# Two routed expert feed-forward passes around multi-head causal attention

A Trainium2 kernel in raw Bass, and a series of changes to it. Each change is traced through the code, then its result is given.

The kernel handles 2048 rows as 16 tiles of 128 in four groups: a feed-forward pass with routed experts, causal attention, then a second feed-forward pass whose first three groups overlap the attention. Each engine runs its own instruction stream, and the strings in `ORDER`, `PLAN` and `EARLY_POOL` fix the order of most of the steps. TensorE writes products into the eight banks of `ps`, ScalarE and VectorE read them, and GpSimd works on SBUF only, for layer-norm scales, row scaling and expert sums. Semaphores that mostly count groups or tiles order every hand-over between the engines. Buffers such as `pair`, `quad` and `base` have two halves used in turn, so a writer waits for the reader of the use before last.

## The inputs

The reference program's inputs, by name, type and shape:

~~~text
L0_attn_x: float32 [1, 2048, 128]
L0_attn_wq: float32 [128, 128]
L0_attn_w_down: float32 [128, 64]
L0_attn_wk_up: float32 [64, 128]
L0_attn_wv_up: float32 [64, 128]
L0_attn_wo: float32 [128, 128]
L0_ffn_in_proj_w: float32 [384, 128]
L0_ffn_in_proj_b: float32 [384]
L0_ffn_out_proj_w: float32 [128, 128]
L0_ffn_out_proj_b: float32 [128]
L0_ffn_ln1_g: float32 [128]
L0_ffn_ln1_b: float32 [128]
L0_ffn_ln2_g: float32 [128]
L0_ffn_ln2_b: float32 [128]
L0_ffn_wg: float32 [128, 8]
L0_ffn_w1: float32 [8, 128, 512]
L0_ffn_b1: float32 [8, 512]
L0_ffn_w2: float32 [8, 512, 128]
L0_ffn_b2: float32 [8, 128]
~~~

## The kernel

This version passes the check below. Parts that the changes do not touch are left out, as marked.

~~~python
from contextlib import ExitStack
from dataclasses import dataclass
import numpy as np
import concourse.bass as bass
from concourse import mybir
from concourse.alu_op_type import AluOpType as ALU
ACT = mybir.ActivationFunctionType
AX = mybir.AxisListType.X
F32 = mybir.dt.float32
BF16 = mybir.dt.bfloat16
I32 = mybir.dt.int32
P = 128
D = 128
S = 2048
T = S // P
G = 4
GT = T // G
GW = GT * P
E = 8
FF = 512
FC = FF // P
CAP = S // E
H = 16
HD = D // H
NG = 4
GH = H // NG
PAGE = 32
PAGES = S // PAGE
EPS = 1e-5
SCALE = float(HD) ** -0.5
SAFE = 40.0
TINY = 1e-37
MASKED = -1e30
Q_PIECE = (2, 0, 0, 0, 1, 1)
K_PIECE = (0, 1, 0, 2, 0, 1)
HALF = P // 2
HALF_GW = GW // 2
PAIRS = H // 2
SHIFT_ROW = len(Q_PIECE) * HD
MASK_ROW = SHIFT_ROW + 3
PER_TILE = P // PAGE
USED = MASK_ROW + GT * (PER_TILE - 1)
VW = HD + 1
VC = 32
assert USED <= HALF
def score_units(c):
    whole = [(0, 1), (2, 3)]
    units = []
    for j in range(GT * c):
        units.append([[[(h, j, GW * c, GW, 0)] for h in pair] for pair in whole])
    j, q = GT * c, GW * c
    units.append([[[(h, j, q, 4 * P, 0)] for h in pair] for pair in whole])
    units.append([[[(h, j + 1, q + P, 3 * P, 0), (h, j + 3, q + 3 * P, P, 3 * P)] for h in pair] for pair in whole])
    units.append([[[(h, j + 2, q + 2 * P, 2 * P, 0), (h + 2, j + 2, q + 2 * P, 2 * P, 2 * P)] for h in (0, 1)]])
    return units
BLOCKS = [(c, g) for c in range(G) for g in range(NG)]
GROUPS = [(k, group) for k, (c, _) in enumerate(BLOCKS) for group in score_units(c)]
UNITS = [(k, m, banks) for m, (k, group) in enumerate(GROUPS) for banks in group]
FIRST_UNIT = [min(n for n, unit in enumerate(UNITS) if unit[1] == m) for m in range(len(GROUPS))]
LAST_UNIT = [max(n for n, unit in enumerate(UNITS) if unit[1] == m) for m in range(len(GROUPS))]
LAST_GROUP = [max(m for m, group in enumerate(GROUPS) if group[0] == k) for k in range(len(BLOCKS))]
TRIED = LAST_GROUP[NG - 1]
SLOTS = 3
PB = 8
OB = 2
AHEAD = SLOTS + 2
# ... lines 67 to 76 left out
TE = GT * E
EARLY = G - 1
PLAN = {
# ... lines 80 to 84 left out
EARLY_AT = [(min(m for m in range(len(GROUPS)) if GROUPS[m][0] == k) + int(word.split("@")[1]),
             (word[0], int(word[1:].split("@")[0]))) for k in PLAN for word in PLAN[k].split()]
EARLY_PE = [(m, step) for m, step in EARLY_AT if step[0] not in "SZ"]
EARLY_BANK = {step: 7 - GROUPS[m][0] % OB for m, step in EARLY_PE}
LAST_EARLY = {GROUPS[m][0]: step for m, step in EARLY_PE}
EXP_AFTER = {LAST_UNIT[m] + AHEAD + 1: i for m, (step, i) in EARLY_PE if step == "L"}
EARLY_POOL = ("X0 B0 P0 M0 C0 X1 B1 E0 P1 M1 C1 E1 E2 E3 Z0 V0 F0 X2 B2 E4 E5 P2 M2 C2 E6 E7 Z1 V1 F1 "
              "E8 E9 E10 E11 Z2 V2 F2")
ORDER = (
    {
        "pe": "A0 W0 A1 P0 P1 D0 C0 D1 D2 L0 A2 C1 P2 R0 A3 D3 P3 K0 D4 L1 D5 D6 D7 R1 H0 K1 C2 C3 B0 E0 E1 L2 "
              "E2 E3 B1 R2 E4 E5 K2 E6 E7 L3 B2 E8 E9 R3 E10 E11 K3 E12 E13 B3 E14 T0 E15 "
              "J0 J1 Q0 Q1 T1 N0 V0 J2 N1 J3 T2 Q2 Q3 J4 V1 N2 J5 Q4 T3 N3 J6 V2 Q5 N4 J7 Q6 N5 Q7 N6 V3 N7",
        "act": "A0 A1 M0 M1 C0 L0 A2 C1 A3 D0 K0 M2 L1 M3 D1 K1 C2 C3 E0 E1 E2 L2 E3 E4 E5 K2 V0 E6 E7 L3 S0 E8 E9 E10 E11 K3 E12 V1 E13 E14 T0 E15 V2 S1 G0 G1 T1 I0 S2 Y0 T2 I1 G2 G3 U0 Y1 S3 I2 T3 G4 I3 U1 G5 Y2 I4 I5 G6 U2 G7 I6 Y3 I7 U3",
        "dve": "10 X0 X1 W0 X2 P0 P1 X3 L0 R0 P2 K0 P3 L1 R1 D0 K1 H0 B0 E0 E1 L2 E2 R2 E3 K2 Z0 B1 E4 E5 F0 L3 E6 E7 R3 B2 E8 E9 K3 Z1 E10 E11 B3 E12 F1 E13 Z2 E14 E15 J0 J1 F2 I0 U0 I1 Z3 J2 U1 J3 F3 J4 Y0 Y1 I2 U2 I3 J5 U3 Y2 J6 Y3 U4 I4 I5 J7 U5 Y4 Y5 I6 U6 I7 U7 Y6 Y7",
        "pool": "X0 X1 X2 P0 P1 X3 D0 B0 B1 B2 B3 P2 P3 C0 C1 E0 E1 C2 E2 E3 Z0 C3 E4 E5 F0 E6 E7 E8 E9 Z1 E10 E11 E12 E13 Z2 "
                "F1 E14 E15 F2 Z3 F3",
    },
    {
        "pe": "O3 A3 P3 C3 L3 R3 K3 B3 E12 E13 E14 E15",
        "act": "A3 M3 C3 L3 K3 E12 E13 E14 E15",
        "dve": "O3 X3 P3 L3 R3 K3 B3 E12 E13 E14 E15 Z3 F3",
        "pool": "X3 P3 C3 B3 E12 E13 E14 E15 Z3",
    },
)
START_WORK = 20
IDLE_WORK = {"C0": (12, 0), "O3": (0, 9), "A3": (0, 3), "P3": (0, 2), "C3": (0, 26), "L3": (0, 4), "R3": (0, 7),
             "K3": (0, 2), "B3": (0, 1)}
def steps(n, engine):
    return [(word[0], int(word[1:])) for word in ORDER[n][engine].split()]
def build(nc, a, out):
    with ExitStack() as ctx:
        def sb(name, shape, dt=F32):
            return ctx.enter_context(nc.sbuf_tensor(name, shape, dt))
        def sem(name):
            return ctx.enter_context(nc.semaphore(name))
        ps = ctx.enter_context(nc.psum_tensor("ps", [P, 8, 512], F32))
# ... lines 122 to 133 left out
        w12 = sb("w12", [P, E * D])
        b12_big = sb("b12_big", [TE + 1, GT, D])
        wqo = sb("wqo", [P, 2, D])
        wdu = sb("wdu", [64, 3, D])
        wkv = sb("wkv", [P, 2, D])
        swap = sb("swap", [P, P])
        idle = sb("idle", [P, GW], BF16)
        wq = sb("wq", [P, D])
        x_tm = sb("x_tm", [P, T, D])
        trio = sb("trio", [P, 3 * S])
        xT = trio[:, 0:S]
        sin = trio[:, S:2 * S]
        cos = trio[:, 2 * S:3 * S]
# ... lines 147 to 160 left out
        def rows(k):
            return arena[:, S * k:S * (k + 1)].rearrange("p (t d) -> p t d", d=D)
# ... lines 163 to 173 left out
        REST_SLOT = 5
# ... lines 175 to 212 left out
        piece_dram = nc.dram_tensor("piece_dram", [2, G, len(Q_PIECE), HD, 2, PAIRS, GW], BF16).ap()
        shift_dram = nc.dram_tensor("shift_dram", [H, S], F32).ap()
        row_dram = nc.dram_tensor("row_dram", [H, S], BF16).ap()
        shift3_dram = nc.dram_tensor("shift3_dram", [3, H, S], BF16).ap()
# ... lines 217 to 227 left out
        max_ready, kept, high_mm, low_mm = (sem(n) for n in ("max_ready", "kept", "high_mm", "low_mm"))
        route, logit_sub, exp_ready, pick_ready, place_mm, coef_ready, coef_mm, coefT_ready = (sem(n) for n in
            ("route", "logit_sub", "exp_ready", "pick_ready", "place_mm", "coef_ready", "coef_mm", "coefT_ready"))
        xb_ready, bias_mm, bias_read = (sem(n) for n in ("xb_ready", "bias_mm", "bias_read"))
        high_ready, pair_ready, quad_ready, z_ready = (sem(n) for n in
            ("high_ready", "pair_ready", "quad_ready", "z_ready"))
        z_part, y1_rows, ones_row = sem("z_part"), sem("y1_rows"), sem("ones_row")
        x_new = [sem(f"x_new_{after}") for after in ("ffn0", "attn", "ffn1")]
        proj_mm, rope_part, rot_mm, high_piece, rest_ready, mid_piece, low_piece = (sem(n) for n in
            ("proj_mm", "rope_part", "rot_mm", "high_piece", "rest_ready", "mid_piece", "low_piece"))
        v_mm, v_ready, v_ones = (sem(n) for n in ("v_mm", "v_ready", "v_ones"))
        piece_out = [sem(f"piece_out{i}") for i in range(4)]
        max_in, max_mm, max_read, top_mm, top_ready, top_out = (sem(n) for n in
            ("max_in", "max_mm", "max_read", "top_mm", "top_ready", "top_out"))
        squared, norm_mm, bound, row_ready, within_mm, flag_ready, true_shift, branched = (sem(n) for n in
            ("squared", "norm_mm", "bound", "row_ready", "within_mm", "flag_ready", "true_shift", "branched"))
        row_out, last_row_out, shift_in, shift3_out, shift_out = (sem(n) for n in ("row_out", "last_row_out", "shift_in", "shift3_out", "shift_out"))
        names = "score_mm", "exp_done", "pv_done", "o_turned", "den_ready", "o_read", "den_floor"
        main = Pass(*(sem(n) for n in names), copied[2])
        again = Pass(*(sem(f"{n}_again") for n in names + ("out_turned",)))
        out_mm, stored, idle_ready = sem("out_mm"), sem("stored"), sem("idle_ready")
        block = ctx.enter_context(nc.Block())
        ROWS, LN1, LN2, ATTN = range(4)
        Y1, OUT = 1, 2
        CHAIN, BIAS, MISC = 4, 6, 7
        def cols(g):
            return slice(GW * g, GW * (g + 1))
        def bank_tiles(b):
            return ps[:, b, :].rearrange("p (t d) -> p t d", d=D)
        def rows_of(v, n=GT):
            return v.unsqueeze(1).to_broadcast([P, n, D])
        def group(g):
            return slice(GT * g, GT * (g + 1))
        def by_head(w):
            return w.rearrange("p (pair two d) -> p d two pair", two=2, d=HD)
        def by_half(w):
            return w.rearrange("p (d two pair) -> p d two pair", two=2, d=HD)
        def normed_groups(kind):
            return {ROWS: 0, LN2: G - 1}.get(kind, G)
        def chunk_of_two(v, g):
            return v[:, GT * (g % 2):GT * (g % 2 + 1), :]
        SMALL, MHA, ROUTE, FOLD = 4, 6, 4, 2
        PACK_DMAS, SHIFT_DMAS = 4, 2
        STORE_DMAS = len(set(Q_PIECE))
        BOUNDS, BOUND_LINE = 4, 3
        HELD = 3
        TEMPLATE_DMAS = 2
        ONE, TWO = 4, 5
        def packed_dmas(g):
            return PACK_DMAS + (TEMPLATE_DMAS if g == G - 1 else 0)
        def pair_of(w):
            return (0, 2, 6)[w % 3]
        @block.sync
        def _(sp):
            def load_x(g):
                sp.dma_start(x_tm[:, group(g), :],
                             a["x"][cols(g), :].rearrange("(t p) d -> p t d", p=P)).then_inc(x_in[g], 16)
# ... lines 285 to 311 left out
            def load_template(chunks, done):
                for half in range(2):
                    sp.dma_start(packed[HALF * half + SHIFT_ROW:HALF * half + USED, chunks, :, :, :],
                                 a["template"].bitcast(BF16)[:, chunks, :, :, :]).then_inc(done, 16)
            load_template(slice(0, G - 1), template_in)
            def load_packed(from_pairs, pairs, c, done):
                for side in range(2):
                    for half in range(2):
                        src = piece_dram[side, c, :, :, half, from_pairs, :].rearrange("b d p n -> (b d) p n")
                        sp.dma_start(packed[HALF * half:HALF * half + SHIFT_ROW, c, side, pairs, :], src).then_inc(done, 16)
# ... lines 322 to 385 left out
            for g in range(G):
                sp.wait_ge(x_new[2], g + 1)
                sp.dma_start(out[cols(g), :].rearrange("(t p) d -> p t d", p=P),
                             x_tm[:, GT * g:GT * (g + 1), :]).then_inc(stored, 16)
            sp.wait_ge(stored, 16 * G)
        @block.gpsimd
        def _(pool):
            def ln_rsqrt(kind, n, g):
                t, q, with_offset = group(g), G * n + g, g < normed_groups(kind)
                pool.wait_ge(ln_var[kind], q + 1)
                pool.tensor_tensor(rstd[:, t], var_eps[:, t], neg_half[:], ALU.pow).then_inc(ln_rstd[kind], 1)
                if with_offset:
                    pool.wait_ge(ln_rstd[kind], q + 1)
                    pool.tensor_tensor(offset[:, t], neg_mean[:, t], rstd[:, t], ALU.mult).then_inc(ln_offset[kind], 1)
            def add_bias(n, g):
                pool.wait_ge(x_new[1] if n else x_in[g], g + 1 if n else 16)
                pool.tensor_tensor(xb[n][:, group(g), :], x_tm[:, group(g), :], rows_of(lnb[:, 1, :]),
                                   ALU.add).then_inc(xb_ready, 1)
            def add_experts(n, t):
                k = T * n + t
                pool.wait_ge(pair_ready, k + 1)
                if t >= 2:
                    pool.wait_ge(z_ready, k - 1)
                q = quad[n][:, t % 2, :]
                pool.tensor_tensor(q, pair[n][:, t % 2, 0:2 * D], pair[n][:, t % 2, 2 * D:4 * D],
                                   ALU.add).then_inc(quad_ready, 1)
                pool.wait_ge(quad_ready, 2 * k + 1)
                pool.tensor_tensor(q[:, 0:D], q[:, 0:D], q[:, D:2 * D], ALU.add).then_inc(quad_ready, 1)
                pool.wait_ge(quad_ready, 2 * k + 2)
                if t % GT == 0:
                    pool.wait_ge(bias_read, G * n + t // GT + 1)
                pool.tensor_tensor(y[:, t, :], q[:, 0:D], base[:, t % (2 * GT), :], ALU.add).then_inc(z_ready, 1)
            def normalise(kind, n, g):
                pool.wait_ge(ln_offset[kind], normed_groups(kind) * n + g + 1)
                for t in range(GT * g, GT * (g + 1)):
                    ins = pool.tensor_scalar(y[:, t, :], y[:, t, :], rstd[:, t:t + 1], offset[:, t:t + 1], ALU.mult, ALU.add)
                ins.then_inc(normed[kind], 1)
            def scale_rows(n, g):
                q = G * n + g
                pool.wait_ge(normed[LN1], q + 1)
                pool.wait_ge(turned[Y1], q + 1)
                if q == 0:
                    pool.wait_ge(prep_dve, PREP_DVE)
                pool.tensor_tensor(y[:, group(g), :], y[:, group(g), :], rows_of(g1_rep[:]), ALU.mult).then_inc(y1_rows, 1)
            pool.memset(neg_half[:], -0.5).then_inc(prep_pool, 1)
            pool.wait_ge(prep_pool, 1)
            def feed_forward(n):
                for step, g in steps(n, "pool"):
                    if step == "X":
                        ln_rsqrt(ROWS, n, g)
                    elif step == "P":
                        ln_rsqrt(LN1, n, g)
                    elif step == "Z":
                        ln_rsqrt(LN2, n, g)
                    elif step == "F" and n == 0:
                        ln_rsqrt(ATTN, n, g)
                    elif step == "D":
                        pool.wait_ge(const_in, 16 * SMALL)
                        pool.tensor_scalar(lnb[:], lnb[:], 0.5, None, ALU.mult).then_inc(prep_pool, 1)
                        pool.wait_ge(prep_pool, 2)
                    elif step == "B":
                        add_bias(n, g)
                    elif step == "C":
                        scale_rows(n, g)
                    elif step == "E":
                        add_experts(n, g)
# ... lines 452 to 463 left out
            for word in EARLY_POOL.split():
# ... lines 465 to 481 left out
                elif step == "F":
                    pool.wait_ge(normed[LN2], EARLY + g + 1)
                    pool.tensor_tensor(y[:, group(g), :], y[:, group(g), :], rows_of(lnb[:, 0, :]), ALU.mult).then_inc(z_part, 1)
                    pool.wait_ge(z_part, G + g + 1)
                    pool.wait_ge(xb_ready, G + g + 1)
                    pool.tensor_tensor(x_tm[:, group(g), :], y[:, group(g), :], xb[1][:, group(g), :],
                                       ALU.add).then_inc(x_new[2], 1)
            feed_forward(1)
        @block.scalar
        def _(act):
            def normalise(kind, n, g, src, dst):
                act.wait_ge(ln_offset[kind], normed_groups(kind) * n + g + 1)
                for t in range(GT * g, GT * (g + 1)):
                    ins = nc.scalar.activation(dst[:, t, :], src[:, t, :], ACT.Identity,
                                               bias=offset[:, t:t + 1], scale=rstd[:, t:t + 1])
                ins.then_inc(normed[kind], 1)
            def copy_turned(kind, n, g, bank, dst):
                act.wait_ge(turned[kind], G * n + g + 1)
                nc.scalar.activation(dst[:, cols(g)], ps[:, bank, :], ACT.Copy).then_inc(copied[kind], 1)
            def gate_exp(n, g):
                act.wait_ge(logit_sub, G * n + g + 1)
                nc.scalar.activation(expo[n][:, group(g), :], logit[n][:, group(g), :], ACT.Exp).then_inc(exp_ready, 1)
            def feed_forward(n):
                for step, g in steps(n, "act"):
# ... lines 506 to 524 left out
                    elif step == "E":
# ... lines 526 to 528 left out
                        if t >= 2:
                            act.wait_ge(pair_ready, k - 1)
                        for e in range(E // 2, E):
                            cut = slice(D * (e - E // 2), D * (e - E // 2 + 1))
                            ins = nc.scalar.activation(prod[n][:, t % 2, cut], ps[:, t % 2, cut], ACT.Copy,
                                                       scale=coef[n][:, t, e:e + 1])
                        ins.then_inc(high_ready, 1)
                    elif step == "V":
                        normalise(LN2, n, g, y, y)
                    elif step == "S":
                        if g >= 2:
                            act.wait_ge(turned[ATTN], g - 1)
                        act.wait_ge(ln_offset[ATTN], g + 1)
                        for t in range(GT):
                            ins = nc.scalar.activation(xn[:, GT * (g % 2) + t, :], x_tm[:, GT * g + t, :], ACT.Identity,
                                                       bias=offset[:, GT * g + t:GT * g + t + 1],
                                                       scale=rstd[:, GT * g + t:GT * g + t + 1])
                        ins.then_inc(normed[ATTN], 1)
                    elif step == "T":
                        copy_turned(ATTN, n, g, ONE, xT)
# ... lines 549 to 573 left out
            def exponentials(n, run):
                act.wait_ge(run.score_mm, n + 1)
                if n >= PB:
                    act.wait_ge(run.pv_done, UNITS[n - PB][1] + 1)
                at = 2 * (n % SLOTS)
                nc.scalar.activation(pexp[:, n % PB, :], ps[:, at:at + 2, :].rearrange("p b n -> p (b n)"), ACT.Exp,
                                     scale=SCALE).then_inc(run.exp_done, 1)
            for n in range(LAST_UNIT[TRIED] + AHEAD):
                if n == REST_SLOT:
# ... lines 583 to 596 left out
        def _(dve):
            def ln_stats_of(kind, n, g, src):
                for t in range(GT * g, GT * (g + 1)):
                    ins = dve.bn_stats(stats[:, t, :], src[:, t, :])
                ins.then_inc(ln_part[kind], 1)
                dve.wait_ge(ln_part[kind], G * n + g + 1)
                for t in range(GT * g, GT * (g + 1)):
                    ins = dve.bn_aggr(mv[:, t, :], stats[:, t, :])
                ins.then_inc(ln_stats[kind], 1)
                dve.wait_ge(ln_stats[kind], G * n + g + 1)
                dve.tensor_scalar(neg_mean[:, group(g)], mv[:, group(g), 0], -1.0, None, ALU.mult)
                dve.tensor_scalar(var_eps[:, group(g)], mv[:, group(g), 1], EPS, None, ALU.add).then_inc(ln_var[kind], 1)
            def by_expert(bank, bank_cols, g):
                return ps[:, bank, bank_cols + TE * g:bank_cols + TE * (g + 1)].rearrange("p (t e) -> p t e", e=E)
            def over_experts(v, g):
                return v[:, group(g)].unsqueeze(2).to_broadcast([P, GT, E])
            def add_attention(g, bank):
                dve.wait_ge(out_mm, g + 1)
                dve.tensor_tensor(x_tm[:, group(g), :], x_tm[:, group(g), :], bank_tiles(bank), ALU.add).then_inc(x_new[1], 1)
            def row_stats(n, g):
                dve.wait_ge(x_new[1] if n else x_in[g], g + 1 if n else 16)
                ln_stats_of(ROWS, n, g, x_tm)
            def add_mha(n, g, bank):
                q = G * n + g
                dve.wait_ge(mha_mm, q + 1)
                dve.wait_ge(ln_rstd[ROWS], q + 1)
                if n == 0:
                    dve.wait_ge(prep_dve, 3)
                for t in range(GT * g, GT * (g + 1)):
                    ins = dve.scalar_tensor_tensor(y[:, t, :], ps[:, bank, D * (t % GT):D * (t % GT + 1)],
                                                   rstd[:, t:t + 1], b_mha[:], ALU.mult, ALU.add)
                ins.then_inc(mha_read, 1)
                dve.wait_ge(mha_read, q + 1)
                ln_stats_of(LN1, n, g, y)
            def sub_max(n, g, bank):
                q, tt = G * n + g, group(g)
                dve.wait_ge(logit_mm, q + 1)
                dve.tensor_reduce(row_max[:, tt], by_expert(bank, 0, g), AX, ALU.max).then_inc(max_ready, 1)
                dve.wait_ge(max_ready, q + 1)
                dve.tensor_tensor(logit[n][:, tt, :], by_expert(bank, 0, g), over_experts(row_max, g),
                                  ALU.subtract).then_inc(logit_sub, 1)
            def pick_expert(n, g):
# ... lines 639 to 641 left out
                dve.wait_ge(exp_ready, q + 1)
                dve.tensor_reduce(row_sum[:, tt], expo[n][:, tt, :], AX, ALU.add).then_inc(route, 1)
                dve.scalar_tensor_tensor(ranked[n][:, tt, :], expo[n][:, tt, :], 1.0, rank[:, tt, :],
                                         ALU.is_ge, ALU.mult).then_inc(route, 1)
                dve.wait_ge(route, 4 * q + 2)
                dve.tensor_reduce(row_pick[:, tt], ranked[n][:, tt, :], AX, ALU.max).then_inc(route, 1)
# ... lines 648 to 653 left out
            def keep_expert(n, g, bank):
                q, tt = G * n + g, group(g)
                dve.wait_ge(place_mm, q + 1)
                dve.wait_ge(pick_ready, 2 * q + 2)
                dve.scalar_tensor_tensor(pick[:, tt, :], by_expert(bank, P, g), float(CAP), pick[:, tt, :],
                                         ALU.is_le, ALU.mult).then_inc(kept, 1)
                dve.wait_ge(kept, q + 1)
                dve.tensor_tensor(coef[n][:, tt, :], pick[:, tt, :], over_experts(gate, g), ALU.mult).then_inc(coef_ready, 1)
                dve.wait_ge(coef_ready, q + 1)
            def add_rows(n, g, bank):
                q = G * n + g
                dve.wait_ge(bias_mm, q + 1)
                dve.wait_ge(y1_rows, q + 1)
                if g >= 2:
                    dve.wait_ge(z_ready, T * n + GT * (g - 1))
                dve.tensor_tensor(chunk_of_two(base, g), bank_tiles(bank), y[:, group(g), :], ALU.add).then_inc(bias_read, 1)
            def low_experts(n, t, bank):
                k = T * n + t
                dve.wait_ge(low_mm, k + 1)
                dve.wait_ge(high_ready, k + 1)
                if t >= 2:
                    dve.wait_ge(quad_ready, 2 * (k - 2) + 1)
                for e in range(E // 2):
                    ins = dve.scalar_tensor_tensor(pair[n][:, t % 2, D * e:D * (e + 1)], ps[:, bank, D * e:D * (e + 1)],
                                                   coef[n][:, t, e:e + 1], prod[n][:, t % 2, D * e:D * (e + 1)],
                                                   ALU.mult, ALU.add)
                ins.then_inc(pair_ready, 1)
            def out_stats(n, g):
                dve.wait_ge(z_ready, T * n + GT * (g + 1))
                ln_stats_of(LN2, n, g, y)
            def feed_forward(n):
                for step, g in steps(n, "dve"):
                    q, tt = G * n + g, group(g)
                    if step == "O":
                        add_attention(g, 2 + g % 2)
                    elif step == "1":
                        dve.memset(coefT[TE:TE + 1, :, :], 1.0).then_inc(ones_row, 1)
                    elif step == "X":
                        row_stats(n, g)
                    elif step == "W":
                        dve.wait_ge(mha_in, 16 * MHA)
                        dve.tensor_copy(bv_rep, bv.to_broadcast([P, D])).then_inc(prep_dve, 1)
                        dve.wait_ge(prep_mm, 2)
                        dve.tensor_tensor(w_mha[:], ps[:, BIAS, 0:D], ident[:], ALU.add).then_inc(prep_dve, 1)
                        dve.tensor_tensor(b_mha[:], ps[:, BIAS, D:2 * D], ob_rep, ALU.add).then_inc(prep_dve, 1)
                        dve.wait_ge(prep_mm, 3)
                        dve.tensor_copy(w_mha[:], ps[:, BIAS, 2 * D:3 * D]).then_inc(prep_dve, 1)
# ... lines 701 to 708 left out
                    elif step == "D":
# ... lines 710 to 714 left out
                        dve.tensor_tensor(b12_cols, ps[:, 2, 0:E].unsqueeze(1).to_broadcast([P, GT, E]),
                                          b2_t.unsqueeze(1).to_broadcast([P, GT, E]), ALU.add).then_inc(prep_dve, 1)
                    elif step == "H":
                        dve.wait_ge(prep_mm, 7)
# ... lines 719 to 757 left out
                    elif step == "U":
# ... lines 759 to 761 left out
                        if w % 2 == 0:
# ... lines 763 to 765 left out
                            dve.wait_ge(bound, at + 2)
                            dve.tensor_scalar(line[:, c:c + 1], bound_k[:, c + 1:c + 2], -0.51, None, ALU.mult).then_inc(bound, 1)
                    elif step == "F":
                        if g < G - 1:
                            dve.wait_ge(normed[LN2], g + 1)
                            dve.tensor_tensor(y[:, tt, :], y[:, tt, :], rows_of(lnb[:, 0, :]), ALU.mult).then_inc(z_part, 1)
                            dve.wait_ge(z_part, q + 1)
                            dve.wait_ge(xb_ready, q + 1)
                            dve.tensor_tensor(x_tm[:, tt, :], y[:, tt, :], xb[n][:, tt, :], ALU.add).then_inc(x_new[0], 1)
                        else:
                            dve.wait_ge(ln_stats[LN2], q + 1)
                            for t in range(GT * g, GT * (g + 1)):
                                ins = dve.scalar_tensor_tensor(y[:, t, :], y[:, t, :], mv[:, t, 0:1], lnb[:, 0, :],
# ... lines 779 to 784 left out
                                ins = dve.scalar_tensor_tensor(x_tm[:, t, :], y[:, t, :], rstd[:, t:t + 1], xb[n][:, t, :],
                                                               ALU.mult, ALU.add)
                            ins.then_inc(x_new[2 * n], 1)
                        if n == 0:
                            dve.wait_ge(x_new[0], g + 1)
                            ln_stats_of(ATTN, n, g, x_tm)
            dve.memset(idle[:], 1.0).then_inc(idle_ready, 1)
            feed_forward(0)
            dve.wait_ge(bound, BOUNDS * G)
            dve.tensor_reduce(bound_q[:], longest[:, 1, :], AX, ALU.max).then_inc(bound, 1)
            dve.wait_ge(bound, BOUNDS * G + 1)
            dve.tensor_scalar(within[:], bound_q[:], bound_k[:, G:G + 1], 2 * SAFE / SCALE, ALU.add, ALU.is_le).then_inc(bound, 1)
            dve.wait_ge(within_mm, 1)
            dve.tensor_scalar(flag[:], ps[0:1, MISC, 0:1], 2.0, float(H), ALU.mult, ALU.add).then_inc(flag_ready, 1)
            def take_output(k, run):
                c, g = BLOCKS[k]
# ... lines 801 to 805 left out
                if k < NG:
                    dve.tensor_scalar(den[:], o_t[:, :, HD], TINY, None, ALU.max).then_inc(run.den_floor, 1)
                    dve.wait_ge(run.den_floor, k + 1)
                dve.reciprocal(den[:], den[:] if k < NG else o_t[:, :, HD]).then_inc(run.den_ready, 1)
                dve.wait_ge(run.den_ready, k + 1)
                if g == 0 and c:
                    dve.wait_ge(run.out_turned, c)
                dve.tensor_tensor(attn_n[:, :, HD * g:HD * (g + 1)], o_t[:, :, 0:HD],
                                  den[:].unsqueeze(2).to_broadcast([P, GW // VC, HD]), ALU.mult).then_inc(run.o_read, 1)
                if g == NG - 1:
                    dve.wait_ge(run.o_read, k + 1)
# ... lines 817 to 893 left out
        def _(pe):
            def tile_of(rows, side, pair, t):
                return packed[rows, t // GT, side, pair, P * (t % GT):P * (t % GT + 1)]
            def by_tile(bank, g, lhs, rhs, done):
                for k in range(GT):
                    n = P * (GT * g + k)
                    ins = pe.matmul(ps[:, bank, D * k:D * (k + 1)], lhs[:, n:n + P], rhs, start=True, stop=True)
                ins.then_inc(done, 1)
            misc_read = {"L": logit_sub, "R": kept, "K": coefT_ready}
            misc_steps = [(step, G * n + g) for n in range(2) for step, g in steps(n, "pe") if step in misc_read]
            def misc_free(step, q):
                at = misc_steps.index((step, q))
                if at:
                    last, of = misc_steps[at - 1]
                    pe.wait_ge(misc_read[last], of + 1)
            def turn_rows(kind, g, src, bank):
                for k in range(GT):
                    ins = pe.transpose(ps[:, bank, P * k:P * (k + 1)], src[:, GT * g + k, :], ident[:])
                ins.then_inc(turned[kind], 1)
            def project_out(g, bank):
                pe.wait_ge(copied[OUT], g + 1)
                if g == 0:
                    pe.wait_ge(wo_in, 16 * GH)
                by_tile(bank, g, oT, wqo[:, 1, :], out_mm)
            def mha(n, g, bank):
                if n == 0:
                    pe.wait_ge(prep_dve, 4)
                pe.wait_ge(copied[ROWS], G * n + g + 1)
                by_tile(bank, g, xT, w_mha[:], mha_mm)
            def logits(n, g, bank):
                pe.wait_ge(copied[Y1], G * n + g + 1)
                if n == 0:
                    pe.wait_ge(route_in, 16 * ROUTE)
                for t in range(GT * g, GT * (g + 1)):
                    ins = pe.matmul(ps[:, bank, E * t:E * (t + 1)], y1T[n][:, P * t:P * (t + 1)], wg[:],
                                    start=True, stop=True)
                ins.then_inc(logit_mm, 1)
            def places(n, g, bank):
                pe.wait_ge(pick_ready, 2 * (G * n + g) + 1)
                first, end = GT * g, GT * (g + 1)
                pe.matmul(ps[:, bank, P + E * first:P + E * end], tri_bf[:, 0, :], pick_bf[:, E * first:E * end],
                          start=True, stop=False)
                for back in range(1, end):
                    at = max(first, back)
                    ins = pe.matmul(ps[:, bank, P + E * at:P + E * end], tri_bf[:, 1, :],
                                    pick_bf[:, E * (at - back):E * (end - back)], start=False, stop=(back == end - 1))
                ins.then_inc(place_mm, 1)
            def turn_coef(n, g, bank):
                pe.wait_ge(coef_ready, G * n + g + 1)
                pe.transpose(ps[0:TE, bank, P * (2 + g % 2):P * (3 + g % 2)],
                             coef[n][:, group(g), :].rearrange("p t e -> p (t e)"), ident[:]).then_inc(coef_mm, 1)
            def bias(n, g, bank):
                pe.wait_ge(coefT_ready, G * n + g + 1)
                pe.matmul(ps[:, bank, :], coefT[:, g, :], b12_big[:].rearrange("p t d -> p (t d)"),
                          start=True, stop=True).then_inc(bias_mm, 1)
            def experts(n, t, high, bank):
                pe.matmul(ps[:, bank, :], y1T[n][:, P * t:P * (t + 1)], w12[:, 512 * high:512 * (high + 1)],
                          start=True, stop=True).then_inc(high_mm if high else low_mm, 1)
            def keep_busy(count, bank=3):
                for _ in range(count):
                    pe.matmul(ps[:, bank, :], idle[:, 0:P], idle[:], start=True, stop=True)
            def feed_forward(n):
                for step, g in steps(n, "pe"):
                    q, bank = G * n + g, CHAIN + g % 2
                    if f"{step}{g}" in IDLE_WORK:
                        keep_busy(IDLE_WORK[f"{step}{g}"][n], 0 if n else 3)
                    if step in misc_read:
                        misc_free(step, q)
                    if step == "W":
                        pe.wait_ge(mha_in, 16 * MHA)
                        pe.matmul(ps[:, BIAS, 0:D], wv, woT, start=True, stop=True).then_inc(prep_mm, 1)
                        keep_busy(4)
                        pe.wait_ge(prep_dve, 1)
                        pe.matmul(ps[:, BIAS, D:2 * D], bv_rep, woT, start=True, stop=True).then_inc(prep_mm, 1)
                        keep_busy(2)
                        pe.wait_ge(prep_dve, 3)
                        pe.matmul(ps[:, BIAS, 2 * D:3 * D], centre[:], w_mha[:], start=True, stop=True).then_inc(prep_mm, 1)
                    elif step == "O":
                        project_out(g, 2 + g % 2)
                    elif step == "A":
                        if n == 0 and g >= 2:
                            pe.wait_ge(copied[Y1], g - 1)
                        pe.wait_ge(x_new[1] if n else x_in[g], g + 1 if n else 16)
                        if n == 0:
                            pe.wait_ge(mha_in, 16 * MHA)
# ... lines 979 to 1003 left out
                    elif step == "H":
                        pe.wait_ge(prep_dve, 5)
                        pe.transpose(ps[0:TE + 1, 2, P:2 * P], b12_all, ident[:]).then_inc(prep_mm, 1)
                        pe.wait_ge(att_in, 16 * 4)
                        pe.matmul(ps[:, 3, 2 * D:3 * D], g1_wide, ident[:], start=True, stop=True)
# ... lines 1009 to 1040 left out
                    elif step == "J":
                        w = g
                        pe.wait_ge(copied[ATTN], w // 2 + 1)
                        if w == 0:
                            pe.wait_ge(high_ready, T)
                        elif w == 1:
                            pe.wait_ge(pair_ready, T)
                        elif w == 2:
                            pe.wait_ge(bias_read, G)
# ... lines 1050 to 1052 left out
                        pe.matmul(ps[:, pair_of(w), :], wq[:] if w % 2 else wkv[:, 0, :], xT[:, cols(w // 2)],
                                  start=True, stop=True).then_inc(proj_mm, 1)
                    elif step == "Q":
                        w = g
# ... lines 1057 to 1061 left out
                        pe.matmul(ps[:, pair_of(w) + 1, :], swap[:], rope[w % 2][:, 1, :], start=False,
                                  stop=True).then_inc(rot_mm, 1)
                    elif step == "N":
                        w = g
# ... lines 1066 to 1068 left out
                        elif w:
                            pe.wait_ge(bound, BOUNDS * (w // 2))
                            pe.wait_ge(row_ready, w // 2)
                        pe.matmul(ps[0:H, TWO, :], head_of[:], square[w % 2], start=True, stop=True).then_inc(norm_mm, 1)
                    elif step == "V":
                        pe.wait_ge(copied[ATTN], min(g + 2, G))
                        if g == G - 1:
                            pe.wait_ge(v_ready, g)
                        by_tile(ONE, g, xT, wkv[:, 1, :], v_mm)
            pe.wait_ge(idle_ready, 1)
            keep_busy(START_WORK)
            feed_forward(0)
            def slot_free(n):
                if n < 2:
                    pe.wait_ge(squared, 2 * G - 1 + n)
                    pe.wait_ge(rest_ready, 2 * G - 1 + n)
                else:
                    pe.wait_ge(v_ready, G)
                    pe.wait_ge(row_ready, G)
                    pe.wait_ge(bound, BOUNDS * G)
            def scores(n, run):
# ... lines 1090 to 1096 left out
                else:
                    pe.wait_ge(run.exp_done, n - SLOTS + 1)
                for i in range(len(banks[0])):
                    for b in range(2):
# ... lines 1101 to 1107 left out
            def values(m, run):
                k, group_units = GROUPS[m]
                c, g = BLOCKS[k]
                first = m == 0 or GROUPS[m - 1][0] != k
                pe.wait_ge(run.exp_done, LAST_UNIT[m] + 1)
                if m == 0:
                    pe.wait_ge(v_ones, 1)
# ... lines 1115 to 1127 left out
            def early_read(step, i):
                done, count = {
                    "O": (x_new[1], i + 1), "A": (copied[ROWS], G + i + 1), "P": (mha_read, G + i + 1),
                    "C": (copied[Y1], G + i + 1), "L": (logit_sub, G + i + 1), "R": (kept, G + i + 1),
                    "K": (coefT_ready, G + i + 1), "B": (bias_read, G + i + 1), "H": (high_ready, T + i + 1),
                    "E": (pair_ready, T + i + 1)}[step]
                pe.wait_ge(done, count)
# ... lines 1135 to 1160 left out
            def attend(groups, done, run):
                for m in groups:
                    for n in range(done, min(LAST_UNIT[m] + AHEAD, len(UNITS))):
                        scores(n, run)
                        done = n + 1
                    if m == 2 and run is main:
                        pe.wait_ge(bound, BOUNDS * G + 2)
                        pe.matmul(ps[0:1, MISC, 0:1], within[:], neg_half[0:H, 0:1], start=True, stop=True).then_inc(within_mm, 1)
                    values(m, run)
                    for at, (where, (step, i)) in enumerate(EARLY_PE):
                        if where == m:
                            early(at, step, i)
# ... lines 1173 to 1175 left out
            with pe.If(beyond_safe > 0):
                pe.sem_inc(branched, 1)
                pe.wait_ge(main.exp_done, LAST_UNIT[TRIED] + AHEAD)
                pe.wait_ge(main.o_turned, NG)
                pe.sem_inc(top_mm, 1)
                with pe.Fori(0, NG) as gg:
# ... lines 1182 to 1202 left out
                attend(range(TRIED + 1), 0, again)
                pe.wait_ge(again.exp_done, LAST_UNIT[TRIED] + AHEAD)
                pe.wait_ge(again.out_turned, 1)
            pe.sem_inc(branched, 1)
            attend(range(TRIED + 1, len(GROUPS)), LAST_UNIT[TRIED] + AHEAD, main)
            early_read(*EARLY_PE[-1][1])
            pe.wait_ge(main.exp_done, len(UNITS))
            feed_forward(1)
PREP_MM, PREP_DVE = 8, 7
def bf16_bits(x):
    return (x.astype(np.float32).view(np.uint32) >> 16).astype(np.uint16)
def constants():
    inv = 1.0 / 10000.0 ** (np.arange(0, HD, 2, dtype=np.float32) / HD)
# ... lines 1216 to 1231 left out
    return {
# ... lines 1233 to 1236 left out
        "rank": np.tile(E - np.arange(E, dtype=np.float32), T),
# ... lines 1238 to 1243 left out
def kernel(**inputs):
# ... lines 1245 to 1261 left out
    a = {k: nc.dram_tensor(f"in_{k}", x.shape, mybir.dt.from_np(x.dtype), kind="ExternalInput").ap()
         for k, x in arrays.items()}
    out = nc.dram_tensor("out_rows", (S, D), F32, kind="ExternalOutput").ap()
# ... lines 1265 to 1268 left out
~~~

## The check

Each version is built for the chip and then run in the instruction-level simulator with its race detector on. The run must end, and the outputs must be finite and agree with the reference within bounds. A version can fail by a data race (a PSUM bank conflict among them), a semaphore race, a deadlock, NaN or inf, wrong values, a read of memory that it has not written, or a refusal by the build. The simulator fills memory that was never written with NaN and refuses most reads of bytes that still belong to an earlier tile.

## Change 1, to the kernel above

~~~diff
--- before.py
+++ after.py
@@ -392,10 +392,15 @@
         def _(pool):
             def ln_rsqrt(kind, n, g):
                 t, q, with_offset = group(g), G * n + g, g < normed_groups(kind)
+                pool.wait_ge(ln_stats[kind], q + 1)
+                pool.tensor_scalar(var_eps[:, t], mv[:, t, 1], EPS, None, ALU.add).then_inc(ln_var[kind], 1)
+                if with_offset:
+                    pool.tensor_scalar(neg_mean[:, t], mv[:, t, 0], -1.0, None, ALU.mult).then_inc(ln_offset[kind], 1)
                 pool.wait_ge(ln_var[kind], q + 1)
                 pool.tensor_tensor(rstd[:, t], var_eps[:, t], neg_half[:], ALU.pow).then_inc(ln_rstd[kind], 1)
                 if with_offset:
                     pool.wait_ge(ln_rstd[kind], q + 1)
+                    pool.wait_ge(ln_offset[kind], 2 * (normed_groups(kind) * n + g) + 1)
                     pool.tensor_tensor(offset[:, t], neg_mean[:, t], rstd[:, t], ALU.mult).then_inc(ln_offset[kind], 1)
             def add_bias(n, g):
                 pool.wait_ge(x_new[1] if n else x_in[g], g + 1 if n else 16)
@@ -416,7 +421,7 @@
                     pool.wait_ge(bias_read, G * n + t // GT + 1)
                 pool.tensor_tensor(y[:, t, :], q[:, 0:D], base[:, t % (2 * GT), :], ALU.add).then_inc(z_ready, 1)
             def normalise(kind, n, g):
-                pool.wait_ge(ln_offset[kind], normed_groups(kind) * n + g + 1)
+                pool.wait_ge(ln_offset[kind], 2 * (normed_groups(kind) * n + g) + 2)
                 for t in range(GT * g, GT * (g + 1)):
                     ins = pool.tensor_scalar(y[:, t, :], y[:, t, :], rstd[:, t:t + 1], offset[:, t:t + 1], ALU.mult, ALU.add)
                 ins.then_inc(normed[kind], 1)
@@ -490,7 +495,7 @@
         @block.scalar
         def _(act):
             def normalise(kind, n, g, src, dst):
-                act.wait_ge(ln_offset[kind], normed_groups(kind) * n + g + 1)
+                act.wait_ge(ln_offset[kind], 2 * (normed_groups(kind) * n + g) + 2)
                 for t in range(GT * g, GT * (g + 1)):
                     ins = nc.scalar.activation(dst[:, t, :], src[:, t, :], ACT.Identity,
                                                bias=offset[:, t:t + 1], scale=rstd[:, t:t + 1])
@@ -538,7 +543,7 @@
                     elif step == "S":
                         if g >= 2:
                             act.wait_ge(turned[ATTN], g - 1)
-                        act.wait_ge(ln_offset[ATTN], g + 1)
+                        act.wait_ge(ln_offset[ATTN], 2 * g + 2)
                         for t in range(GT):
                             ins = nc.scalar.activation(xn[:, GT * (g % 2) + t, :], x_tm[:, GT * g + t, :], ACT.Identity,
                                                        bias=offset[:, GT * g + t:GT * g + t + 1],
@@ -603,9 +608,6 @@
                 for t in range(GT * g, GT * (g + 1)):
                     ins = dve.bn_aggr(mv[:, t, :], stats[:, t, :])
                 ins.then_inc(ln_stats[kind], 1)
-                dve.wait_ge(ln_stats[kind], G * n + g + 1)
-                dve.tensor_scalar(neg_mean[:, group(g)], mv[:, group(g), 0], -1.0, None, ALU.mult)
-                dve.tensor_scalar(var_eps[:, group(g)], mv[:, group(g), 1], EPS, None, ALU.add).then_inc(ln_var[kind], 1)
             def by_expert(bank, bank_cols, g):
                 return ps[:, bank, bank_cols + TE * g:bank_cols + TE * (g + 1)].rearrange("p (t e) -> p t e", e=E)
             def over_experts(v, g):
~~~

The change moves the computation of `var_eps` and `neg_mean` from VectorE's `ln_stats_of` to GpSimd's `ln_rsqrt`, and gives `ln_offset` two increments per group that has an offset. Two things are to be checked: whether every wait on `ln_offset` names the count at which its group's `offset` is complete, and whether `mv` keeps a group's statistics until GpSimd has read them.

Every printed increment of `ln_offset[kind]` is made by GpSimd in `ln_rsqrt`: two for a group with an offset, none for the others. `normed_groups` gives 0 for ROWS, 3 for LN2 and 4 for LN1 and ATTN. With i = `normed_groups(kind) * n + g`, the `neg_mean` write brings the count to 2i + 1 and the `offset` write to 2i + 2. GpSimd waits for 2i + 1 before it reads `neg_mean`; both `normalise` functions wait for 2i + 2, and step `S`, with n = 0, for 2g + 2. Each wait names its own value.

`mv` is shared by all kinds. LN1's `bn_aggr` follows the wait on `ln_rstd[ROWS]` in `add_mha`, and the `pow` behind that count waited for `ln_var`. LN2's follows `z_ready`, reached through `bias_read`, `y1_rows` and `normed[LN1]`, hence after `ln_offset[LN1]`. ATTN's follows step `F`, which waits for `normed[LN2]` in groups 0 to 2 and reads `rstd` in group 3. The second pass waits for `x_new[1]`, added after attention has consumed the ATTN rows. Every overwrite finds GpSimd's read finished.

Verdict: it passes the check.

Result: the version passed the check.

## Change 2, on top of change 1

~~~diff
--- before.py
+++ after.py
@@ -408,12 +408,7 @@
                                    ALU.add).then_inc(xb_ready, 1)
             def add_experts(n, t):
                 k = T * n + t
-                pool.wait_ge(pair_ready, k + 1)
-                if t >= 2:
-                    pool.wait_ge(z_ready, k - 1)
                 q = quad[n][:, t % 2, :]
-                pool.tensor_tensor(q, pair[n][:, t % 2, 0:2 * D], pair[n][:, t % 2, 2 * D:4 * D],
-                                   ALU.add).then_inc(quad_ready, 1)
                 pool.wait_ge(quad_ready, 2 * k + 1)
                 pool.tensor_tensor(q[:, 0:D], q[:, 0:D], q[:, D:2 * D], ALU.add).then_inc(quad_ready, 1)
                 pool.wait_ge(quad_ready, 2 * k + 2)
@@ -680,6 +675,11 @@
                                                    coef[n][:, t, e:e + 1], prod[n][:, t % 2, D * e:D * (e + 1)],
                                                    ALU.mult, ALU.add)
                 ins.then_inc(pair_ready, 1)
+                dve.wait_ge(pair_ready, k + 1)
+                if t >= 2:
+                    dve.wait_ge(z_ready, k - 1)
+                dve.tensor_tensor(quad[n][:, t % 2, :], pair[n][:, t % 2, 0:2 * D], pair[n][:, t % 2, 2 * D:4 * D],
+                                  ALU.add).then_inc(quad_ready, 1)
             def out_stats(n, g):
                 dve.wait_ge(z_ready, T * n + GT * (g + 1))
                 ln_stats_of(LN2, n, g, y)
~~~

The change moves the first add of `add_experts`, from `pair` into `quad`, to VectorE at the end of `low_experts`, so that both engines increment `quad_ready`. Two things are to be checked: whether VectorE's wait on `z_ready` can always be met by GpSimd steps that do not depend on it, and whether each count awaited on `quad_ready` implies that the add it stands for has finished.

VectorE's new wait asks for `z_ready >= k - 1`, which GpSimd reaches by finishing tile k - 2. That tile needs VectorE's own earlier add and, at the start of a group, `bias_read`. In VectorE's first-pass list `B0`, `B1`, `B2` and `B3` stand before `E0`, `E4`, `E8` and `E12`, so this wait asks for nothing that lies behind it.

`quad_ready` now has two writers. For tile 0, VectorE's add makes it 1. GpSimd passes its wait for 1, issues the second add into `q[:, 0:D]`, and waits for `2 * k + 2`, which is 2. Tile 1 has t = 1, so both guards `if t >= 2` in `low_experts` are skipped. VectorE then needs only `low_mm`, `high_ready` and its own `pair_ready` before it adds tile 1 and increments `quad_ready`.

Nothing orders that increment after GpSimd's wait for 2. The count 2 can be tile 0's second add or VectorE's add of tile 1. When it is the latter, the add into `y[:, t, :]` is released while the sum it reads from `q[:, 0:D]` has not been reported finished.

Verdict: it fails with a semaphore race.

Result: the version failed with a semaphore race.

~~~text
SemaphoreRace: DVE (I-2187) increments semaphore 184:quad_ready from 2 to 3 and is not ordered after Pool (I-411)'s wait for it >= 2, which can be met by Pool (I-409) (incremented it to 2) and also by this update: on hardware the wait may pass after either.
~~~

## Change 3, on top of change 1

~~~diff
--- before.py
+++ after.py
@@ -107,9 +107,6 @@
         "pool": "X3 P3 C3 B3 E12 E13 E14 E15 Z3",
     },
 )
-START_WORK = 20
-IDLE_WORK = {"C0": (12, 0), "O3": (0, 9), "A3": (0, 3), "P3": (0, 2), "C3": (0, 26), "L3": (0, 4), "R3": (0, 7),
-             "K3": (0, 2), "B3": (0, 1)}
 def steps(n, engine):
     return [(word[0], int(word[1:])) for word in ORDER[n][engine].split()]
 def build(nc, a, out):
@@ -137,7 +134,6 @@
         wdu = sb("wdu", [64, 3, D])
         wkv = sb("wkv", [P, 2, D])
         swap = sb("swap", [P, P])
-        idle = sb("idle", [P, GW], BF16)
         wq = sb("wq", [P, D])
         x_tm = sb("x_tm", [P, T, D])
         trio = sb("trio", [P, 3 * S])
@@ -245,7 +241,7 @@
         names = "score_mm", "exp_done", "pv_done", "o_turned", "den_ready", "o_read", "den_floor"
         main = Pass(*(sem(n) for n in names), copied[2])
         again = Pass(*(sem(f"{n}_again") for n in names + ("out_turned",)))
-        out_mm, stored, idle_ready = sem("out_mm"), sem("stored"), sem("idle_ready")
+        out_mm, stored = sem("out_mm"), sem("stored")
         block = ctx.enter_context(nc.Block())
         ROWS, LN1, LN2, ATTN = range(4)
         Y1, OUT = 1, 2
@@ -790,7 +786,6 @@
                         if n == 0:
                             dve.wait_ge(x_new[0], g + 1)
                             ln_stats_of(ATTN, n, g, x_tm)
-            dve.memset(idle[:], 1.0).then_inc(idle_ready, 1)
             feed_forward(0)
             dve.wait_ge(bound, BOUNDS * G)
             dve.tensor_reduce(bound_q[:], longest[:, 1, :], AX, ALU.max).then_inc(bound, 1)
@@ -951,23 +946,16 @@
             def experts(n, t, high, bank):
                 pe.matmul(ps[:, bank, :], y1T[n][:, P * t:P * (t + 1)], w12[:, 512 * high:512 * (high + 1)],
                           start=True, stop=True).then_inc(high_mm if high else low_mm, 1)
-            def keep_busy(count, bank=3):
-                for _ in range(count):
-                    pe.matmul(ps[:, bank, :], idle[:, 0:P], idle[:], start=True, stop=True)
             def feed_forward(n):
                 for step, g in steps(n, "pe"):
                     q, bank = G * n + g, CHAIN + g % 2
-                    if f"{step}{g}" in IDLE_WORK:
-                        keep_busy(IDLE_WORK[f"{step}{g}"][n], 0 if n else 3)
                     if step in misc_read:
                         misc_free(step, q)
                     if step == "W":
                         pe.wait_ge(mha_in, 16 * MHA)
                         pe.matmul(ps[:, BIAS, 0:D], wv, woT, start=True, stop=True).then_inc(prep_mm, 1)
-                        keep_busy(4)
                         pe.wait_ge(prep_dve, 1)
                         pe.matmul(ps[:, BIAS, D:2 * D], bv_rep, woT, start=True, stop=True).then_inc(prep_mm, 1)
-                        keep_busy(2)
                         pe.wait_ge(prep_dve, 3)
                         pe.matmul(ps[:, BIAS, 2 * D:3 * D], centre[:], w_mha[:], start=True, stop=True).then_inc(prep_mm, 1)
                     elif step == "O":
@@ -1077,8 +1065,6 @@
                         if g == G - 1:
                             pe.wait_ge(v_ready, g)
                         by_tile(ONE, g, xT, wkv[:, 1, :], v_mm)
-            pe.wait_ge(idle_ready, 1)
-            keep_busy(START_WORK)
             feed_forward(0)
             def slot_free(n):
                 if n < 2:
@@ -1208,7 +1194,6 @@
             pe.sem_inc(branched, 1)
             attend(range(TRIED + 1, len(GROUPS)), LAST_UNIT[TRIED] + AHEAD, main)
             early_read(*EARLY_PE[-1][1])
-            pe.wait_ge(main.exp_done, len(UNITS))
             feed_forward(1)
 PREP_MM, PREP_DVE = 8, 7
 def bf16_bits(x):
~~~

The change removes the `keep_busy` matmuls with their `idle` buffer and `idle_ready` semaphore, and drops the wait on `main.exp_done` before `feed_forward(1)`. Two things are to be checked: whether the last `exponentials` reads of `ps` are ordered before the matmuls of `feed_forward(1)` that write those banks, and whether no remaining step relies on what `keep_busy` wrote or on its `idle_ready` wait.

`exponentials` reads two of the banks 0 to 5 and increments `main.exp_done` once per unit. A block has 8c + 5 units, so the four values of c give 68, and four head groups give 272. The final `attend` ends in `values` for the last group, where `pe.wait_ge(run.exp_done, LAST_UNIT[m] + 1)` has `LAST_UNIT[m]` = 271 and asks for 272. The dropped line asked for `len(UNITS)`, the same 272. The matmuls of `feed_forward(1)` come later in TensorE's program, and the Trainium skill's TensorE page says matmuls start in program order, so the last reads are over before any of these writes.

`keep_busy` wrote products of ones into bank 3, or bank 0 in the second pass, with `start=True, stop=True` and no increment. The `start=False` matmul of `Q` uses banks 1, 3 and 7 alike, and the helper touched only one of them; `places` opens its own sum with `start=True`. `idle_ready` covered only the memset of `idle`, which is gone with its readers. TensorE's first steps, `A0` and `W0`, carry their own waits on `x_in` and `mha_in`.

Verdict: it passes the check.

Result: the version passed the check.

## Change 4, on top of change 3

~~~diff
--- before.py
+++ after.py
@@ -97,7 +97,7 @@
               "J0 J1 Q0 Q1 T1 N0 V0 J2 N1 J3 T2 Q2 Q3 J4 V1 N2 J5 Q4 T3 N3 J6 V2 Q5 N4 J7 Q6 N5 Q7 N6 V3 N7",
         "act": "A0 A1 M0 M1 C0 L0 A2 C1 A3 D0 K0 M2 L1 M3 D1 K1 C2 C3 E0 E1 E2 L2 E3 E4 E5 K2 V0 E6 E7 L3 S0 E8 E9 E10 E11 K3 E12 V1 E13 E14 T0 E15 V2 S1 G0 G1 T1 I0 S2 Y0 T2 I1 G2 G3 U0 Y1 S3 I2 T3 G4 I3 U1 G5 Y2 I4 I5 G6 U2 G7 I6 Y3 I7 U3",
         "dve": "10 X0 X1 W0 X2 P0 P1 X3 L0 R0 P2 K0 P3 L1 R1 D0 K1 H0 B0 E0 E1 L2 E2 R2 E3 K2 Z0 B1 E4 E5 F0 L3 E6 E7 R3 B2 E8 E9 K3 Z1 E10 E11 B3 E12 F1 E13 Z2 E14 E15 J0 J1 F2 I0 U0 I1 Z3 J2 U1 J3 F3 J4 Y0 Y1 I2 U2 I3 J5 U3 Y2 J6 Y3 U4 I4 I5 J7 U5 Y4 Y5 I6 U6 I7 U7 Y6 Y7",
-        "pool": "X0 X1 X2 P0 P1 X3 D0 B0 B1 B2 B3 P2 P3 C0 C1 E0 E1 C2 E2 E3 Z0 C3 E4 E5 F0 E6 E7 E8 E9 Z1 E10 E11 E12 E13 Z2 "
+        "pool": "X0 X1 X2 P0 P1 X3 D0 B0 B1 C0 B2 B3 P2 C1 P3 C2 E0 E1 C3 E2 E3 Z0 E4 E5 F0 E6 E7 E8 E9 Z1 E10 E11 E12 E13 Z2 "
                 "F1 E14 E15 F2 Z3 F3",
     },
     {
~~~

The change reorders GpSimd's steps in the first feed-forward, so that the `scale_rows` steps `C0` to `C3` come earlier among the `B`, `P` and `E` steps. Two things are to be checked: whether `turned[Y1]` reaches the counts that `C2` and `C3` await without the `E` steps now behind them, and whether `prep_dve` reaches `PREP_DVE` without the `P2` and `P3` now behind `C0`.

`turned[Y1]` is counted by TensorE, whose list reads `K1 C2 C3 B0 E0`: the transposes of groups 2 and 3 precede its first `E` step. The counts 3 and 4 that GpSimd's `C2` and `C3` await therefore need no `E` step of GpSimd.

GpSimd's `C0` has q = 0 and runs `pool.wait_ge(prep_dve, PREP_DVE)`, which asks for 7. VectorE's `W0` makes four of these increments, and another is the `b12_cols` add in `D0`. VectorE's list reads `P3 L1 R1 D0 K1 H0`, so `D0` stands behind `R1`.

`R1` picks experts for group 1 and waits for `exp_ready >= 2`, which ScalarE's `gate_exp` gives in step `L1`. ScalarE's list reads `K0 M2 L1`, and `M2` normalises LN1's group 2, so it needs `ln_offset[LN1]` at 2 × 2 + 2 = 6. GpSimd's `P0` and `P1` supply 4; the fifth and sixth come from `P2`, now behind `C0`. GpSimd waits on VectorE, VectorE on ScalarE and ScalarE on GpSimd. TensorE then stops in `places` for group 1, awaiting `pick_ready >= 3`.

Verdict: it deadlocks.

Result: the version deadlocked.

~~~text
DeadlockException: Deadlock detected!
simulate(): machine quiescent with 58 timeline(s) still parked — deadlock:
  core 0 I-2230: parked on SemWait { wait: SyncWait { sync_type: semaphore, id: 173, ant_name: Some("exp_ready"), wait_mode: sem_ge_imm, wait_value: Some(2), wait_reg: None }, receive_overhead_ns: 7 }
  core 0 I-2231: parked on DeviceAcquire { device: Engine { engine: DVE, component: WAIT_STAGE }, role: OTHER, parts: DeviceParts { mask: 65535, mode: 0 } }
  core 0 I-2233: parked on DeviceAcquire { device: Engine { engine: DVE, component: WAIT_STAGE }, role: OTHER, parts: DeviceParts { mask: 65535, mode: 0 } }
  core 0 I-2234: parked on DeviceAcquire { device: Engine { engine: DVE, component: WAIT_STAGE }, role: OTHER, parts: DeviceParts { mask: 65535, mode: 0 } }
[cut]
~~~

## Change 5, to the kernel above

~~~diff
--- before.py
+++ after.py
@@ -231,6 +231,7 @@
         xb_ready, bias_mm, bias_read = (sem(n) for n in ("xb_ready", "bias_mm", "bias_read"))
         high_ready, pair_ready, quad_ready, z_ready = (sem(n) for n in
             ("high_ready", "pair_ready", "quad_ready", "z_ready"))
+        half_ready = sem("half_ready")
         z_part, y1_rows, ones_row = sem("z_part"), sem("y1_rows"), sem("ones_row")
         x_new = [sem(f"x_new_{after}") for after in ("ffn0", "attn", "ffn1")]
         proj_mm, rope_part, rot_mm, high_piece, rest_ready, mid_piece, low_piece = (sem(n) for n in
@@ -403,15 +404,10 @@
                                    ALU.add).then_inc(xb_ready, 1)
             def add_experts(n, t):
                 k = T * n + t
-                pool.wait_ge(pair_ready, k + 1)
-                if t >= 2:
-                    pool.wait_ge(z_ready, k - 1)
                 q = quad[n][:, t % 2, :]
-                pool.tensor_tensor(q, pair[n][:, t % 2, 0:2 * D], pair[n][:, t % 2, 2 * D:4 * D],
-                                   ALU.add).then_inc(quad_ready, 1)
-                pool.wait_ge(quad_ready, 2 * k + 1)
-                pool.tensor_tensor(q[:, 0:D], q[:, 0:D], q[:, D:2 * D], ALU.add).then_inc(quad_ready, 1)
-                pool.wait_ge(quad_ready, 2 * k + 2)
+                pool.wait_ge(quad_ready, k + 1)
+                pool.tensor_tensor(q[:, 0:D], q[:, 0:D], q[:, D:2 * D], ALU.add).then_inc(half_ready, 1)
+                pool.wait_ge(half_ready, k + 1)
                 if t % GT == 0:
                     pool.wait_ge(bias_read, G * n + t // GT + 1)
                 pool.tensor_tensor(y[:, t, :], q[:, 0:D], base[:, t % (2 * GT), :], ALU.add).then_inc(z_ready, 1)
@@ -672,12 +668,17 @@
                 dve.wait_ge(low_mm, k + 1)
                 dve.wait_ge(high_ready, k + 1)
                 if t >= 2:
-                    dve.wait_ge(quad_ready, 2 * (k - 2) + 1)
+                    dve.wait_ge(quad_ready, k - 1)
                 for e in range(E // 2):
                     ins = dve.scalar_tensor_tensor(pair[n][:, t % 2, D * e:D * (e + 1)], ps[:, bank, D * e:D * (e + 1)],
                                                    coef[n][:, t, e:e + 1], prod[n][:, t % 2, D * e:D * (e + 1)],
                                                    ALU.mult, ALU.add)
                 ins.then_inc(pair_ready, 1)
+                dve.wait_ge(pair_ready, k + 1)
+                if t >= 2:
+                    dve.wait_ge(z_ready, k - 1)
+                dve.tensor_tensor(quad[n][:, t % 2, :], pair[n][:, t % 2, 0:2 * D], pair[n][:, t % 2, 2 * D:4 * D],
+                                  ALU.add).then_inc(quad_ready, 1)
             def out_stats(n, g):
                 dve.wait_ge(z_ready, T * n + GT * (g + 1))
                 ln_stats_of(LN2, n, g, y)
~~~

The change moves the add from `pair` into `quad` to VectorE's `low_experts`, leaves `quad_ready` to that add, and counts GpSimd's second add on a new semaphore, `half_ready`. Two things are to be checked: whether every wait on `quad_ready` and `half_ready` names the count of its own tile, and whether VectorE's wait on `z_ready` protects `quad` and can be met in every step order.

`quad_ready` is now incremented only by VectorE, once per tile, so `k + 1` means that tile k's add from `pair` is done. GpSimd waits for that before its second add. That add alone increments `half_ready`, and its wait for `k + 1` precedes the add into `y`. In `low_experts`, `quad_ready >= k - 1` shows that tile k - 2's half of `pair` has been read before it is overwritten, and `pair_ready >= k + 1` covers VectorE's own new values.

`z_ready >= k - 1` means GpSimd's last add of tile k - 2 has finished, and that add is the last reader of the half of `quad` that VectorE then writes. Tiles 0 and 1 of the second pass come after `out_stats` has awaited `z_ready >= 16`.

The old wait, `2 * (k - 2) + 1`, already required GpSimd to reach step `E` of tile k - 2. Finishing that step adds only the need for `bias_read`. Both printed VectorE lists put `B` before its group's first `E`: `B0 E0`, `B1 E4`, `B2 E8`, `B3 E12`. No circle arises in them; the VectorE order of the second pass's early groups is left out.

Verdict: it passes the check.

Result: the version passed the check.
